# A change to a kernel

A Trainium2 kernel in raw Bass. Each change is traced through the code before it is run; then its result is given, and at the end why.

## The inputs

From the reference program:

~~~python
kernel_name = 'mk_macaron_d1_jaxref_r8_ac37a9'
_drawn_inputs = setup_inputs
def setup_inputs(seed: int=0):
    np.random.seed(seed)
    _w = jnp.asarray
    def _L0_attn_setup():
        import jax, jax.numpy as jnp
        import numpy as np
        D_MODEL = 128
        NUM_HEADS = 16
        D_K = D_MODEL // NUM_HEADS
        BATCH, SEQ = (2, 256)
        key = jax.random.key(seed)
        k = jax.random.split(key, 5)
        std = np.sqrt(2.0 / (D_MODEL + D_MODEL)).astype(np.float32)
        return {'x': jax.random.normal(k[0], (BATCH, SEQ, D_MODEL), dtype=jnp.float32), 'WQ': jax.random.normal(k[1], (D_MODEL, D_MODEL), dtype=jnp.float32) * std, 'WK': jax.random.normal(k[2], (D_MODEL, D_MODEL), dtype=jnp.float32) * std, 'WV': jax.random.normal(k[3], (D_MODEL, D_MODEL), dtype=jnp.float32) * std, 'WO': jax.random.normal(k[4], (D_MODEL, D_MODEL), dtype=jnp.float32) * std}
    _L0_attn_in = _L0_attn_setup()
    def _L0_ffn_setup():
        import jax, jax.numpy as jnp
        import numpy as np
        B, T, D, H, E, TOPK = (2, 256, 128, 256, 8, 2)
        key = jax.random.key(seed)
        ks = jax.random.split(key, 5)
        s_in = 1.0 / np.sqrt(D)
        s_hid = 1.0 / np.sqrt(H)
        return {'x': jax.random.normal(ks[0], (B, T, D), dtype=jnp.float32), 'gate_w': jax.random.normal(ks[1], (E, D), dtype=jnp.float32) * s_in, 'w1': jax.random.normal(ks[2], (E, H, D), dtype=jnp.float32) * s_in, 'w2': jax.random.normal(ks[3], (E, D, H), dtype=jnp.float32) * s_hid, 'w3': jax.random.normal(ks[4], (E, H, D), dtype=jnp.float32) * s_in}
    _L0_ffn_in = _L0_ffn_setup()
    _d = {'L0_attn_x': _L0_attn_in['x'], 'L0_attn_WQ': _L0_attn_in['WQ'], 'L0_attn_WK': _L0_attn_in['WK'], 'L0_attn_WV': _L0_attn_in['WV'], 'L0_attn_WO': _L0_attn_in['WO'], 'L0_ffn_gate_w': _L0_ffn_in['gate_w'], 'L0_ffn_w1': _L0_ffn_in['w1'], 'L0_ffn_w2': _L0_ffn_in['w2'], 'L0_ffn_w3': _L0_ffn_in['w3']}
    _x0 = _d['L0_attn_x']
    _d['L0_attn_x'] = jax.random.normal(jax.random.fold_in(jax.random.key(seed), 1), (16, 256, 128), dtype=_x0.dtype)
    del _x0
    return _d
def setup_inputs(seed=0):
    import zlib
    import numpy as np
    out = dict(_drawn_inputs(seed))
    spreads = {}
    factors = {}
    for name, (base, spread) in spreads.items():
        noise = np.random.default_rng([zlib.crc32(name.encode()), seed]).standard_normal(out[name].shape)
        drawn = base * np.exp(spread * noise) if base else spread * noise
        out[name] = jnp.asarray(drawn.astype(out[name].dtype))
    for name, factor in factors.items():
        out[name] = (out[name] * factor).astype(out[name].dtype)
    return out
~~~

## The kernel

This version passes the check below. Parts that the changes do not touch are left out, as marked.

~~~python
from contextlib import ExitStack
import numpy as np
import concourse.bass as bass
from concourse import mybir
F32 = mybir.dt.float32
F16 = mybir.dt.float16
BF16 = mybir.dt.bfloat16
I32 = mybir.dt.int32
ALU = mybir.AluOpType
ACT = mybir.ActivationFunctionType
AX = mybir.AxisListType
P = 128
D = 128
SEQ = 256
HEADS, DK = 16, 8
E, HID = 8, 256
TILES = 4
GTOK = TILES * P
CHUNKS = E * HID // P
LAG = 3
HG = 4
PAIRS = 8
HALF = 64
# ... lines 24 to 28 left out
SLOTS = 256
# ... lines 30 to 32 left out
RT = (24, 20)
# ... lines 34 to 36 left out
NT = tuple((2 * n * P + E * (SLOTS - 1)) // SLOTS for n in RT)
LOOPS = tuple((n - LAG) // 4 for n in NT)
# ... lines 39 to 46 left out
Y_TILE = (0, NT[0])
# ... lines 48 to 52 left out
D_Y = 2
# ... lines 54 to 59 left out
def freed(n):
    return n + 1
def done(n, depth=0):
    return n + 1 + depth
def build_macaron(nc, x_in, w_up1, w_up3, w_down, w_small, out, batches):
    groups = batches * SEQ // GTOK
# ... lines 66 to 71 stand in the diff
        def sb(name, shape, dt):
            return ctx.enter_context(nc.sbuf_tensor(name, shape, dt))
        def sem(name):
            return ctx.enter_context(nc.semaphore(name))
        X = sb("X", [P, groups * TILES * D], F32)
# ... lines 77 to 88 left out
        ident_b = sb("ident_b", [P, P], BF16)
        causal = sb("causal", [P, 4, P], BF16)
# ... lines 91 to 96 left out
        before = sb("before", [P, E, E], F32)
# ... lines 98 to 134 left out
        qksplit = sb("qksplit", [P, 2, 4, GTOK], F16)
        zc = sb("zc", [P, 2, 2, PAIRS, GTOK], F16)
# ... lines 137 to 140 left out
        negmax_t = sb("negmax_t", [P, 2, SEQ], F16)
# ... lines 142 to 167 left out
        bank = ctx.enter_context(nc.psum_tensor("bank", [P, 8, 512], F32))
        B_H1, B_H3, B_T = 0, 2, 5
        B_Y = 4, 7
        B_S, B_ST, B_O = 0, 2, 5
# ... lines 172 to 184 left out
        consts = sem("consts")
# ... lines 186 to 192 left out
        m0_freed = sem("m0_freed")
# ... lines 194 to 207 left out
        y_copied = sem("y_copied")
# ... lines 209 to 231 left out
        s_reduced = sem("s_reduced")
        m_combined = sem("m_combined")
        clamp_done = sem("clamp_done")
        m_placed = sem("m_placed")
        st_ready = sem("st_ready")
# ... lines 237 to 239 left out
        m1_ready = sem("m1_ready")
        m1_freed = sem("m1_freed")
        oh_done = sem("oh_done")
        ol_done = sem("ol_done")
# ... lines 244 to 249 stand in the diff
        held = sem("held")
        def hold(eng, what, value):
            eng.wait_ge(what, value)
            eng.sem_inc(held, 1)
        def no_use(eng, use, count):
            if count is m1_freed:
                eng.wait_ge(m1_freed, use)
                eng.wait_ge(m1_ready, use + 1)
            eng.sem_inc(count, 1)
        def unit_count(s, k):
            return s * (RT[0] // D_YG)
        CONSTS = 23
        block = ctx.enter_context(nc.Block())
        M0_ATT = 1
        LOOP0, FIRST = 2, 10
        ROUTED = FIRST + 2
# ... lines 266 to 272 left out
        def m0_use(g, which=0):
            if isinstance(g, int) and (g < 2 or g == 2 and which < 3):
                return M0_ATT + 4 * g + which
            if isinstance(g, int) and g == groups - 1 and which == 3:
                return M0_ATT + 42
            return M0_ATT + 6 * g - 6 + which + (2 if which == 3 else 0)
# ... lines 279 to 287 stand in the diff
            return io_use(s, q, LOOPS[s] + (1 if q < LAG else 0))
        def q_dense(s, e):
            return (Q_DENSE[s] + e) % 4
        def x_free(s, i):
            if isinstance(i, int) and i == 0:
# ... lines 293 to 300 left out
        def b_ok(b):
            return not isinstance(b, int) or b < batches
        def G_ok(g):
            return not isinstance(g, int) or g < groups
        AHEAD = 4
        def score_bank(b, q, u):
            k = AHEAD + u
# ... lines 308 to 315 stand in the diff
            return m1_use(b) + 2
        M1_TAIL = m1_use(batches)
        @block.sync
        def _(sp):
            xv = x_in.rearrange("(t p) d -> p t d", p=P)
            Xv = X[:, :].rearrange("p (t d) -> p t d", d=D)
            for g in range(groups):
                sp.dma_start(Xv[:, g * TILES:(g + 1) * TILES, :], xv[:, g * TILES:(g + 1) * TILES, :])\
                    .then_inc(x_loaded[g], 16)
                if g == 0:
                    sp.dma_start(wsmall_f[:, :], w_small).then_inc(small_loaded, 16)
            def fill(k):
                sp.dma_start(sorted_x[k].rearrange("(t p) d -> p t d", p=P),
                             zeros[:, :].unsqueeze(1).broadcast_to([P, rows[k] // P, 2 * D])).then_inc(zeroed[k], 16)
# ... lines 330 to 333 left out
            sp.wait_ge(consts, 1)
# ... lines 335 to 340 left out
                             [:, bass.ds(i, 1)].rearrange("p a u d -> p (a u) d")).then_inc(xg_loaded[q], 16)
            def store(s, q, j):
                i = 4 * j + q
                hold(sp, y_copied, done(Y_TILE[s] + i, D_Y))
# ... lines 345 to 350 stand in the diff
                    for q in range(D_IO):
                        load(s, q, j)
                with sp.Fori(2, LOOPS[s]) as j:
                    for q in range(D_IO):
                        load(s, q, j)
                        store(s, q, j - 2)
                for q in range(D_IO):
                    if q < LAG:
                        load(s, q, LOOPS[s])
# ... lines 360 to 388 stand in the diff
            def finished(t, n):
                sp.dma_start(ov[:, t:t + n, :], Xv[:, t:t + n, :]).then_inc(out_done, 16)
            for m in range(BLOCKS[1]):
                if m > 0:
                    sp.wait_ge(x_sum, 2 * (RT[0] + TILES * m))
                    finished(TILES * (m - 1), TILES)
                sp.wait_ge(y_added, done(Y_DENSE[1] + E * m + E - 1, D_Y))
                finished(D0[1] + 2 * m, 2)
            sp.wait_ge(out_done, 16 * (2 * BLOCKS[1] - 1))
        @block.gpsimd
        def _(pool):
            ps = nc.gpsimd
            ps.memset(zeros[:, :], 0.0).then_inc(consts, 1)
            ps.memset(minus_half[:, :], -0.5).then_inc(consts, 1)
            ps.memset(ident[:, :], 0.0).then_inc(consts, 1)
            pool.wait_ge(consts, 3)
            ps.affine_select(out=ident[:, :], in_=ident[:, :], compare_op=ALU.not_equal, fill=1.0, base=0,
                             pattern=[[-1, P]], channel_multiplier=1).then_inc(consts, 1)
# ... lines 407 to 440 left out
            def layer_norm(n):
                hold(pool, ln_mean, TILES * (n + 1))
                ps.tensor_scalar(var_eps[:, :], meanvar[:, :, 1], EPS, None, ALU.add).then_inc(eps_added, 1)
                pool.wait_ge(eps_added, done(n))
                ps.tensor_tensor(rstd[:, :], var_eps[:, :], minus_half[:, :], ALU.pow).then_inc(rstd_done, 1)
            def route_norm(s, g, buf):
                n = GROUPS * s + g
                hold(pool, r_mean, TILES * (n + 1))
                ps.tensor_scalar(r_var_eps[:, buf, :], r_meanvar[:, buf, :, 1], EPS, None, ALU.add)\
                    .then_inc(r_eps_added, 1)
                pool.wait_ge(r_eps_added, done(n))
                ps.tensor_tensor(r_rstd[:, buf, :], r_var_eps[:, buf, :], minus_half[:, :], ALU.pow)\
                    .then_inc(r_rstd_done, 1)
# ... lines 454 to 467 left out
            def gather(s, t):
# ... lines 469 to 479 left out
            def gather_at(t, buf):
# ... lines 481 to 484 left out
                for k in range(2):
                    ps.indirect_dma_start(
                        out=yg[:, buf, k, :], out_offset=None, in_=sorted_y[0],
                        in_offset=bass.IndirectOffsetOnAxis(ap=row_now[:, buf, k:k + 1], axis=0))\
                        .then_inc(gathered[buf], 16)
# ... lines 490 to 497 left out
            for t in range(D_YG):
                gather(0, t)
            def clamp(b, q):
                hold(pool, m_combined, done(b))
                ps.tensor_scalar(negmax_h[:, q % 2],
# ... lines 503 to 521 stand in the diff
                            batch_pace(b, u)
                            scatter(1, (first + n) // 2, ks=[(first + n) % 2])
            clamp(0, 0)
            for b in range(LOOP0):
                step(b, b, b // 2, gathers=add_units(0, b))
            with pool.Fori(0, 2) as i:
                for q in range(LOOP0, LOOP0 + 4):
                    step(4 * i + q, q, 2 * i + q // 2, gathers=add_units(i, q),
                         route=(2 * i + q // 2 - 1, q // 2 % 2) if q % 2 else None)
            sent = 0
            for b in range(FIRST, batches):
                moments = () if b < ROUTED else (5, 6, 6, 7) if b == ROUTED else (0, 1, 1, 2, 3, 4, 5, 5, 6, 7)
                step(b, b % 4, b // 2, scores=b + 1 < batches, ln=b // 2 + 2 < groups,
                     route=(b // 2 - 1, b // 2 % 2) if b % 2 else None, scatters=(sent, moments))
# ... lines 536 to 543 left out
        def _(act):
            s_ = nc.scalar
# ... lines 546 to 567 left out
            def transposed(g):
                act.wait_ge(m0_ready, done(m0_route(g)))
                s_.activation(xth[:, 0].rearrange("p a b -> p (a b)"), bank[:, B_M0, :].bitcast(F16),
                              ACT.Copy).then_inc(m0_freed, 1)
            def tanh(n, t0, count):
                act.wait_ge(gate_diff, n + 1)
                s_.activation(top[:, 5, t0:t0 + count], top[:, 4, t0:t0 + count], ACT.Tanh, scale=0.5 / WSCALE)\
                    .then_inc(gate_tanh, 1)
# ... lines 576 to 607 left out
            def experts(s, beside=None, dense_next=False):
                def four(j, last=False):
# ... lines 610 to 671 left out
            def q_high(G, par):
                act.wait_ge(m0_ready, done(m0_use(G, 1)))
                s_.activation(qksplit[:, par, 1, :], bank[:, B_M0, :], ACT.Copy, scale=1.0 / WSCALE)\
                    .then_inc(m0_hi, 1)
            def k_high(G, par):
                act.wait_ge(m0_ready, done(m0_use(G, 2)))
                s_.activation(qksplit[:, par, 2, :], bank[:, B_M0, :], ACT.Copy, scale=1.0 / WSCALE)\
                    .then_inc(m0_hi, 1)
            def v_copy(G, par):
                act.wait_ge(m0_ready, done(m0_use(G, 3)))
                s_.activation(vaug[:, par, :, :, 0:DK],
                             bank[:, B_M0, :].rearrange("p (t h d) -> p t h d", t=TILES, d=DK),
                             ACT.Copy, scale=1.0 / WSCALE).then_inc(m0_freed, 1)
            def o_copy(b, q, half):
                act.wait_ge(pv_done, done(4 * b + 2 * half + 1, D_PT))
                s_.activation(ot[:, q % 2, 2 * half:2 * half + 2, :].rearrange("p a b -> p (a b)"),
                             bank[:, B_O, :], ACT.Copy).then_inc(o_copied, 1)
            def max_copy(b, q, use):
                act.wait_ge(m1_ready, done(use))
                if not isinstance(b, int) or b > 1:
# ... lines 692 to 704 stand in the diff
            def step(b, q, G, prev=True, route=None):
                for u in range(PAIRS):
                    hg = u // 2
                    if u % 2 == 0:
                        act.wait_ge(pv_done, freed(4 * b + hg))
# ... lines 710 to 724 stand in the diff
                        else:
# ... lines 726 to 761 stand in the diff
                for q in range(LOOP0, LOOP0 + 4):
                    step(4 * i + q, q, 2 * i + q // 2, route=2 * i + q // 2 - 1 if q % 2 else None)
            for b in range(FIRST, batches):
                step(b, b % 4, b // 2, route=b // 2 - 1 if b % 2 else None)
# ... lines 766 to 780 left out
        def _(dve):
# ... lines 782 to 796 left out
            def normalise(n, t, tile):
                if t == 0:
                    dve.wait_ge(rstd_done, done(n))
                v_.tensor_scalar(xn[:, t, :], x_tile(tile), meanvar[:, t, 0:1], rstd[:, t:t + 1],
                                 ALU.subtract, ALU.mult).then_inc(xn_done, 1)
            def x_low(n_hi, use, par):
                dve.wait_ge(m0_hi, done(n_hi))
                v_.tensor_tensor(xl[:, par, :], bank[:, B_M0, :], xh[:, par, :], ALU.subtract)\
                    .then_inc(m0_freed, 1)
            def hi_use(g):
                return 3 * g
            def row_stats(g, buf, tiles):
                for t in tiles:
                    v_.bn_stats(r_stats[:, buf, t, :], x_tile(TILES * g + t)).then_inc(r_stated, 1)
            def row_means(s, g, buf):
# ... lines 812 to 823 stand in the diff
            def rows_low(s, g):
                dve.wait_ge(xs_hi, GROUPS * s + g + 1)
                sl = bass.ds(TILES * g, TILES)
# ... lines 827 to 832 left out
            def logits(g):
                dve.wait_ge(m0_ready, done(m0_route(g) + 1))
                v_.tensor_copy(logit[:, bass.ds(TILES * g, TILES), :],
                               bank[:, B_M0, 0:TILES * E].rearrange("p (a b) -> p a b", b=E))\
                    .then_inc(m0_freed, 1)
# ... lines 838 to 847 left out
            def first(src, peak, which, hot, t0, n):
# ... lines 849 to 922 left out
            def add(s, t, buf, uses):
                dve.wait_ge(gathered[buf], 32 * (unit_count(s, buf) + uses + 1))
                tile = R0[s] + t
                for k in range(2):
                    v_.scalar_tensor_tensor(x_tile(tile), yg[:, buf, k, :],
                                            weight[:, s, k, bass.ds(tile, 1)],
                                            x_tile(tile), ALU.mult, ALU.add).then_inc(x_sum, 1)
                    dve.wait_ge(x_sum, 2 * (RT[0] * s + t) + k + 1)
# ... lines 931 to 944 left out
            def experts(s, beside=None, dense_next=False):
                def four(j, last=False):
                    for u in range(4):
                        i = 4 * j + u + LAG
                        low_part(U_TILE[s] + i - 1, (u + LAG - 1) % 4)
                        product(U_TILE[s] + i, (u + LAG) % 4)
                        if beside and isinstance(j, int):
                            beside(i)
# ... lines 953 to 1010 left out
            def q_low(G, par):
                dve.wait_ge(m0_hi, done(3 * G + 1))
                v_.scalar_tensor_tensor(qksplit[:, par, 0, :], bank[:, B_M0, :], 1.0 / WSCALE,
                                        qksplit[:, par, 1, :], ALU.mult, ALU.subtract).then_inc(m0_freed, 1)
            def k_low(G, par):
# ... lines 1016 to 1025 stand in the diff
                part = negmax[:, q % 2].rearrange("p h a s -> p s (h a)")
                v_.tensor_tensor(part[:, 1, :], part[:, 1, :], part[:, 2, :], ALU.min).then_inc(m_combined, 1)
            def o_norm(b, u0, qb):
                use = u0 + qb
                view = bank[:, B_M1, :].rearrange("p (h r) -> p h r", r=32)
                dve.wait_ge(m1_ready, done(use))
                v_.reciprocal(rden[:, qb, :], view[:, :, DK]).then_inc(rden_done, 1)
                dve.wait_ge(rden_done, 2 * (b - 1) + qb + 1)
                v_.tensor_tensor(on[:, qb, :].rearrange("p (h d) -> p h d", d=DK), view[:, :, 0:DK],
                                 rden[:, qb, :].unsqueeze(2).broadcast_to([P, HEADS, DK]), ALU.mult)\
                    .then_inc(m1_freed, 1)
            def o_low(b):
                dve.wait_ge(oh_done, b)
                v_.tensor_tensor(ol[:, :], bank[:, B_M1, 0:SEQ], oh[:, :], ALU.subtract).then_inc(m1_freed, 1)
            def x_add(b, u0, tail=False):
                dve.wait_ge(m1_ready, done(u0 + (3 if tail else 4)))
# ... lines 1042 to 1080 stand in the diff
                            logits(route)
                    if isinstance(b, int) and b == ROUTED:
                        if k == 0:
                            dve.wait_ge(m0_freed, m0_route(GATED - 1) + 2)
# ... lines 1085 to 1091 left out
                        if k == 6:
                            tile_experts(1)
                        if k == 7:
                            weights(1, 1, 0, RT[1])
# ... lines 1096 to 1111 stand in the diff
                else:
                    no_use(dve, max_use(b) + 1, m1_freed)
                    no_use(dve, max_use(b) + 2, m1_freed)
            def attention_norm(g):
                for t in range(TILES):
                    ln_stat(g, t, TILES * g + t)
# ... lines 1118 to 1148 stand in the diff
                for q in range(LOOP0, LOOP0 + 4):
                    step(4 * i + q, q, 2 * i + q // 2, adds=add_units(i, q),
                         route=2 * i + q // 2 - 1 if q % 2 else None, buf=q // 2 % 2)
            for b in range(FIRST, batches):
# ... lines 1153 to 1157 left out
            dve.wait_ge(m1_freed, M1_TAIL + 4)
            statistics(1, GROUPS - 1, GROUPS % 2)
            normalise_rows(1, GROUPS - 1, GROUPS % 2)
            def last_group(slot):
                if slot == 3:
                    rows_low(1, GROUPS - 1)
                if slot == 6:
                    logits(GROUPS - 1)
                    dve.wait_ge(m0_freed, m0_route(GROUPS - 1) + 2)
# ... lines 1167 to 1173 left out
            def late_adds(unit):
                t, odd = divmod(unit - 8, 2)
# ... lines 1176 to 1185 left out
        def _(pe):
            t_ = nc.tensor
            pe.sem_inc(y_ready, D_HID)
            pe.sem_inc(pv_done, D_PT)
            def x_transpose(n, use):
                pe.wait_ge(xn_done, TILES * (n + 1))
                if not isinstance(use, int) or use > 0:
                    pe.wait_ge(m0_freed, use)
                for t in range(TILES):
                    last = t_.transpose(bank[:, B_M0, t * P:(t + 1) * P], xn[:, t, :], ident[:, :])
                last.then_inc(m0_ready, 1)
# ... lines 1197 to 1228 left out
            def transpose_rows(g):
                pe.wait_ge(xs_lo, GROUPS + g + 1)
                pe.wait_ge(m0_freed, m0_route(g))
                transposes(bank[:, B_M0, :].bitcast(F16), g).then_inc(m0_ready, 1)
# ... lines 1233 to 1312 left out
            def experts(s, beside=None, dense_next=False):
                def four(j, last=False):
# ... lines 1315 to 1373 left out
            pe.wait_ge(m0_freed, M0_ATT)
            WQ, WK, WV, WO = (slice(k * D, (k + 1) * D) for k in range(4))
            def project(G, par, which):
                use = m0_use(G, 1 + which)
                pe.wait_ge(m0_freed, use)
# ... lines 1379 to 1381 left out
                else:
                    for t in range(TILES):
                        toks = slice(t * P, (t + 1) * P)
                        last = split_product(bank[:, B_M0, toks], xh[:, par, toks], xl[:, par, toks],
                                             wsh[:, WV], wsl[:, WV])
# ... lines 1387 to 1409 stand in the diff
                par, e = (q // 2) % 2, q % 2
                if u == 0:
                    pe.wait_ge(m_placed, 32 * (b + 1))
                pe.wait_ge(exp_done, freed(PAIRS * b + u))
# ... lines 1414 to 1419 left out
            def score_t_masks():
# ... lines 1421 to 1423 left out
                last.then_inc(st_ready, 1)
            def max_transpose(b, q, use):
                pe.wait_ge(clamp_done, done(b))
                if not isinstance(use, int) or use > 0:
                    pe.wait_ge(m1_freed, use)
                dst = bank[0:HEADS, B_M1, :].bitcast(F16)
                for qb in range(2):
                    last = t_.transpose(dst[:, qb * P:(qb + 1) * P], negmax_h[:, q % 2, qb, :], ident_h[:, :])
                last.then_inc(m1_ready, 1)
            def values(b, q, hg):
                v = 4 * b + hg
                par, e = (q // 2) % 2, q % 2
# ... lines 1436 to 1439 left out
                buf = pt[:, hg]
# ... lines 1441 to 1449 left out
            def o_back(b, q, u0, qb):
                use = u0 + qb
                pe.wait_ge(o_copied, done(2 * (b - 1) + 1, D_O))
                pe.wait_ge(m1_freed, use)
                for hg in range(HG):
                    last = t_.transpose(bank[:, B_M1, hg * P:(hg + 1) * P],
                                        ot[:, (q - 1) % 2, hg, qb * P:(qb + 1) * P], ident[:, :])
                last.then_inc(m1_ready, 1)
            def o_transpose(use):
                pe.wait_ge(m1_freed, use)
                for qb in range(2):
                    last = t_.transpose(bank[:, B_M1, qb * P:(qb + 1) * P], on[:, qb, :], ident[:, :])
                last.then_inc(m1_ready, 1)
            def o_project(use):
                pe.wait_ge(m1_freed, use)
# ... lines 1465 to 1468 left out
            def step(b, q, G, prev=True, route=None):
                par = (q // 2 + 1) % 2
                for u in range(PAIRS):
                    ahead = score_bank(b, q, u)
                    if ahead is not None:
                        score_products(*ahead, G + 1 if ahead[1] % 2 == 0 else None)
                    score_t_products(b, q, u)
# ... lines 1476 to 1514 stand in the diff
                            for use in (max_use(b) + 1, max_use(b) + 2):
# ... lines 1516 to 1539 stand in the diff
                for q in range(LOOP0, LOOP0 + 4):
                    step(4 * i + q, q, 2 * i + q // 2, route=2 * i + q // 2 - 1 if q % 2 else None)
            for b in range(FIRST, batches):
                step(b, b % 4, b // 2, route=b // 2 - 1 if b % 2 else None)
# ... lines 1544 to 1548 left out
            pe.wait_ge(exp_done, done(PAIRS * batches - 1, D_ST))
            pe.wait_ge(m1_freed, M1_TAIL + 4)
# ... lines 1551 to 1564 left out
def kernel(L0_attn_x, L0_attn_WQ, L0_attn_WK, L0_attn_WV, L0_attn_WO, L0_ffn_gate_w, L0_ffn_w1,
# ... lines 1566 to 1569 left out
    batches, seq, d = x.shape
# ... lines 1571 to 1583 left out
~~~

## The check

Each version is built for the chip and then run in the instruction-level simulator with its race detector on. The run must end, and the outputs must be finite and agree with the reference within bounds. A version can fail by a data race, a semaphore race, a deadlock, NaN or inf, wrong values, a read of memory that it has not written, or a refusal by the build. The simulator fills memory that was never written with NaN and refuses most reads of bytes that still belong to an earlier tile.

## Change 1, to the kernel above

~~~diff
--- before.py
+++ after.py
@@ -66,6 +66,7 @@
     assert groups == GROUPS and batches == 2 * GROUPS
     rows = [n * SLOTS for n in NT]
     sorted_x = [nc.dram_tensor(f"sorted_x{k}", (rows[k], 2 * D), F16, kind="Internal").ap() for k in range(2)]
+    qk_rows = [nc.dram_tensor(f"qk_rows{k}", (P, 4, GTOK), F16, kind="Internal").ap() for k in range(2)]
     sorted_y = [nc.dram_tensor(f"sorted_y{k}", (rows[k], D), F32, kind="Internal").ap() for k in range(2)]
     ctx = ExitStack()
     with ctx:
@@ -244,6 +245,7 @@
         rden_done = sem("rden_done")
         on_done = sem("on_done")
         x_attn = sem("x_attn")
+        qk_stored = sem("qk_stored")
         zc_done = [sem("zc_done0"), sem("zc_done1")]
         vaug_set = sem("vaug_set")
         out_done = sem("out_done")
@@ -279,9 +281,10 @@
         def rounds(eng, s, four):
             for j in range(EARLY_ROUNDS[s]):
                 four(j)
-            with eng.Fori(EARLY_ROUNDS[s], LOOPS[s] - 1) as j:
+            with eng.Fori(EARLY_ROUNDS[s], LOOPS[s] - LATE_ROUNDS[s]) as j:
                 four(j)
-            four(LOOPS[s] - 1, last=True)
+            for j in range(LOOPS[s] - LATE_ROUNDS[s], LOOPS[s]):
+                four(j, last=j == LOOPS[s] - 1)
         def io_use(s, q, j):
             return (LOOPS[0] + (1 if q < LAG else 0) if s else 0) + j
         def io_all(s, q):
@@ -308,8 +311,13 @@
             seq, pos = (b + 1, q + 1) if k < PAIRS else (b + 2, q + 2)
             return None if isinstance(seq, int) and seq >= batches else (seq, pos, k % PAIRS)
         EARLY_ROUNDS = (0, 2)
+        LATE_ROUNDS = (2, 1)
         def v_at(b):
-            return 4 if isinstance(b, int) and b == ROUTED else 2
+            return 6 if isinstance(b, int) and b == ROUTED else 3
+        def late(b):
+            return 2 if isinstance(b, int) and b == 0 else 0
+        def score_banks(n):
+            return B_S if n % 2 == 0 else B_ST
         def m1_use(b):
             return 5 * b - 1
         def max_use(b):
@@ -345,6 +353,39 @@
                 sp.dma_start(sorted_y[s].rearrange("(t u p) d -> p t u d", p=P, u=2)
                              [:, bass.ds(i, 1)].rearrange("p a u d -> p (a u) d"), yb[:, q])\
                     .then_inc(y_stored[q], 16)
+            def keep_products(g, par):
+                hold(sp, m0_freed, m0_use(g, 2) + 1)
+                for half in range(2):
+                    if not isinstance(g, int) or g > 1:
+                        hold(sp, zc_done[half], 48 * (g - 1))
+                sp.dma_start(qk_rows[par], qksplit[:, par]).then_inc(qk_stored, 16)
+            def stack(g, par, half):
+                hold(sp, qk_stored, 16 * (g + 1))
+                if not isinstance(g, int) or g > 1:
+                    hold(sp, st_ready, done(PAIRS * (2 * g - 3) + 4 * half + 3))
+                src = qk_rows[par].rearrange("(h i) c t -> i c h t", i=2 * DK)
+                pairs = slice(4 * half, 4 * half + 4)
+                for r, parts in enumerate((slice(1, 3), slice(1, 4, 2), slice(0, 3, 2))):
+                    for side in range(2):
+                        part = (parts.start, (parts.start + (parts.step or 1)))[side]
+                        sp.dma_start(zc[r:P:8, par, side, pairs, :], src[:, part, pairs, :])\
+                            .then_inc(zc_done[half], 16)
+            def place_max(b, q):
+                hold(sp, m1_freed, (max_use(b - 1) + 1) if not isinstance(b, int) or b > 0 else 1)
+                e = q % 2
+                for a in range(2):
+                    r = HALF * (a + 1) - 1
+                    sp.dma_start(zc[r:r + 1, (q // 2) % 2, 0, :, e * SEQ:(e + 1) * SEQ],
+                                 negmax_t[a:HEADS:2, q % 2, :]).then_inc(m_placed, 16)
+            def step(b, q, G):
+                fresh = q % 2 == 1 and G_ok(G + 2)
+                if fresh:
+                    keep_products(G + 2, (q // 2) % 2)
+                    stack(G + 2, (q // 2) % 2, 0)
+                if b_ok(b + 1):
+                    place_max(b + 1, q + 1)
+                if fresh:
+                    stack(G + 2, (q // 2) % 2, 1)
             def experts(s):
                 sp.wait_ge(scattered[s], 16 * 2 * RT[s])
                 for j in range(2):
@@ -360,29 +401,26 @@
                     store(s, q, LOOPS[s] - 2)
                 for q in range(D_IO):
                     store(s, q, LOOPS[s] - 1)
+                    if s == 0 and q == 1:
+                        keep_products(0, 0)
+                    if s == 0 and q == 2:
+                        sp.wait_ge(consts, CONSTS)
+                        for half in range(2):
+                            stack(0, 0, half)
                 for q in range(LAG):
                     store(s, q, LOOPS[s])
-            experts(0)
-            sp.wait_ge(consts, CONSTS)
-            def stack(g, par):
-                hold(sp, m0_freed, m0_use(g, 2) + 1)
-                for half in range(2):
-                    if not isinstance(g, int) or g > 0:
-                        hold(sp, zc_done[half], 192 * g)
-                for hp in range(PAIRS):
-                    if not isinstance(g, int) or g > 1:
-                        hold(sp, st_ready, PAIRS * (2 * g - 3) + hp + 1)
-                    rows = qksplit[16 * hp:16 * hp + 16, par]
-                    for r, parts in enumerate((rows[:, 1:3], rows[:, 1:4:2], rows[:, 0:3:2])):
-                        sp.dma_start(zc[r:P:8, par, :, hp, :], parts).then_inc(zc_done[hp // 4], 16)
-            stack(0, 0)
-            stack(1, 1)
-            stack(2, 0)
+            keep_products(1, 1)
+            for half in range(2):
+                stack(1, 1, half)
+            place_max(0, 0)
+            for b in range(LOOP0):
+                step(b, b, b // 2)
             fill(1)
             with sp.Fori(0, 2) as i:
-                stack(2 * i + 3, 1)
-                stack(2 * i + 4, 0)
-            stack(groups - 1, 1)
+                for q in range(LOOP0, LOOP0 + 4):
+                    step(4 * i + q, q, 2 * i + q // 2)
+            for b in range(FIRST, batches):
+                step(b, b % 4, b // 2)
             sp.wait_ge(pv_done, done(4 * batches - 1, D_PT))
             experts(1)
             ov = out.rearrange("(t p) d -> p t d", p=P)
@@ -503,19 +541,23 @@
                                  negmax[:, q % 2].rearrange("p h a s -> p s (h a)")[:, 0:2, :],
                                  -MLIMIT, MLIMIT, ALU.max, ALU.min).then_inc(clamp_done, 1)
             def step(b, q, G, scores=True, ln=True, gathers=(), route=None, scatters=(None, ())):
-                for t, buf, _ in gathers:
-                    if isinstance(b, int):
-                        gather(0, t)
-                    else:
-                        gather_at(t, buf)
-                if route is not None:
-                    route_norm(1, *route)
+                for n in range(2):
+                    if n < len(gathers):
+                        t, buf, _ = gathers[n]
+                        if isinstance(b, int):
+                            gather(0, t)
+                        else:
+                            gather_at(t, buf)
+                    if n == 0 and route is not None:
+                        route_norm(1, *route)
+                if q % 2 == 0 and ln and not late(b):
+                    layer_norm(G + 2)
                 first, moments = scatters
                 for slot in range(PAIRS):
                     if slot == 3:
                         if scores:
                             clamp(b + 1, q + 1)
-                        if q % 2 == 0 and ln:
+                        if q % 2 == 0 and ln and late(b):
                             layer_norm(G + 2)
                     for n, u in enumerate(moments):
                         if u == slot:
@@ -692,13 +734,6 @@
                     act.wait_ge(m_placed, 32 * (b - 1))
                 s_.activation(negmax_t[0:HEADS, q % 2, :], bank[0:HEADS, B_M1, :].bitcast(F16)[:, 0:SEQ],
                               ACT.Copy).then_inc(m1_freed, 1)
-            def place_max(b, q, use):
-                hold(act, m1_freed, use + 1)
-                e = q % 2
-                for a in range(2):
-                    r = HALF * (a + 1) - 1
-                    s_.dma_start(zc[r:r + 1, (q // 2) % 2, 0, :, e * SEQ:(e + 1) * SEQ],
-                                 negmax_t[a:HEADS:2, q % 2, :]).then_inc(m_placed, 16)
             def o_high(use):
                 act.wait_ge(m1_ready, done(use))
                 s_.activation(oh[:, :], bank[:, B_M1, 0:SEQ], ACT.Copy).then_inc(oh_done, 1)
@@ -710,15 +745,17 @@
                     act.wait_ge(st_ready, done(PAIRS * b + u))
                     s_.activation(pt[:, hg, (u % 2) * 768:(u % 2 + 1) * 768].rearrange("p (a n) -> p a n", a=2),
                                   bank[:, B_ST:B_ST + 2, 0:384], ACT.Exp, scale=SM_SCALE).then_inc(exp_done, 1)
-                    if u == 1 and prev:
+                    if u == 0 and prev:
                         o_copy(b - 1, q - 1, 1)
                     if q % 2 == 1 and G_ok(G + 2):
                         if u == 1:
                             q_high(G + 2, (q // 2) % 2)
                         if u == 3:
                             k_high(G + 2, (q // 2) % 2)
-                    if q % 2 == 0 and u == v_at(b) + 1 and G_ok(G + 1):
+                    if q % 2 == 0 and u == v_at(b) and G_ok(G + 1):
                         v_copy(G + 1, (q // 2 + 1) % 2)
+                    if isinstance(b, int) and b == ROUTED and u == 3:
+                        tanh(1, 0, RT[1])
                     if u == 4:
                         if b_ok(b + 1):
                             max_copy(b + 1, q + 1, max_use(b))
@@ -726,36 +763,33 @@
                             no_use(act, max_use(b), m1_freed)
                         if route is not None:
                             rows_high(1, route)
-                    if isinstance(b, int) and b == ROUTED and u == 3:
-                        tanh(1, 0, RT[1])
                     if u == 5:
-                        if b_ok(b + 1):
-                            place_max(b + 1, q + 1, max_use(b))
                         if prev:
                             o_high(m1_use(b) + 3)
-                    if u == 6:
                         o_copy(b, q, 0)
-                        if route is not None:
-                            transposed(route)
-                    if q % 2 == 0 and u == 7 and G_ok(G + 2):
+                    if q % 2 == 0 and u == 5 + late(b) and G_ok(G + 2):
                         x_high(m0_use(G + 2), (q // 2) % 2)
+                    if u == 6 and route is not None:
+                        transposed(route)
             def first_groups(slot):
-                if slot == NT[0] - 2:
+                first = NT[0] - 6
+                if slot == first:
                     x_high(m0_use(0), 0)
-                if slot == NT[0] - 1:
+                if slot == first + 1:
                     q_high(0, 0)
-                if slot == NT[0]:
+                if slot == first + 2:
                     k_high(0, 0)
-                if slot == NT[0] + 1:
+                if slot == first + 3:
                     v_copy(0, 0)
-                if slot == NT[0] + 2:
+                if slot == first + 4:
                     x_high(m0_use(1), 1)
+                if slot == first + 5:
+                    q_high(1, 1)
+                if slot == first + 6:
+                    k_high(1, 1)
             act.wait_ge(vaug_set, 2)
             experts(0, first_groups)
-            q_high(1, 1)
-            k_high(1, 1)
             max_copy(0, 0, 0)
-            place_max(0, 0, 0)
             step(0, 0, 0, prev=False)
             step(1, 1, 0)
             with act.Fori(0, 2) as i:
@@ -812,12 +846,12 @@
                 for t in range(TILES):
                     hold(dve, r_stated, TILES * (GROUPS * s + g) + t + 1)
                     v_.bn_aggr(r_meanvar[:, buf, t, :], r_stats[:, buf, t, :]).then_inc(r_mean, 1)
-            def normalise_rows(s, g, buf):
+            def normalise_rows(s, g, buf, tiles=range(TILES)):
                 n = GROUPS * s + g
                 dve.wait_ge(r_rstd_done, done(n))
                 if not isinstance(n, int) or n > 0:
                     dve.wait_ge(xs_lo, n)
-                for t in range(TILES):
+                for t in tiles:
                     v_.tensor_scalar(r_xn[:, t, :], x_tile(TILES * g + t),
                                      r_meanvar[:, buf, t, 0:1], r_rstd[:, buf, t:t + 1], ALU.subtract, ALU.mult)\
                         .then_inc(r_xn_done, 1)
@@ -1016,10 +1050,10 @@
                 dve.wait_ge(m0_hi, done(3 * G + 2))
                 v_.scalar_tensor_tensor(qksplit[:, par, 3, :], bank[:, B_M0, :], 1.0 / WSCALE,
                                         qksplit[:, par, 2, :], ALU.mult, ALU.subtract).then_inc(m0_freed, 1)
-            def row_max(b, q, k):
+            def row_max(b, q, k, b0=B_S):
                 dve.wait_ge(s_ready, done(PAIRS * b + k))
                 v_.tensor_reduce(negmax[:, q % 2, k],
-                                 bank[:, B_S:B_S + 2, 0:384].rearrange("p a (s k) -> p a s k", k=P),
+                                 bank[:, b0:b0 + 2, 0:384].rearrange("p a (s k) -> p a s k", k=P),
                                  AX.X, ALU.max, negate=True).then_inc(s_reduced, 1)
             def combine_max(b, q):
                 dve.wait_ge(s_reduced, done(PAIRS * b + PAIRS - 1, D_S))
@@ -1042,39 +1076,40 @@
                 v_.scalar_tensor_tensor(x_tile(2 * (b - 1), 2), bank[:, B_M1, 0:2 * D], 1.0 / WSCALE,
                                         x_tile(2 * (b - 1), 2), ALU.mult, ALU.add).then_inc(m1_freed, 1)
             def step(b, q, G, prev=True, adds=(), route=None, buf=None):
-                first = isinstance(b, int) and b == 0
+                first = late(b) > 0
+                odd = q % 2 == 1
                 for k in range(PAIRS):
                     ahead = score_bank(b, q, k)
                     if ahead is not None:
                         row_max(*ahead)
                     if k == 3 and b_ok(b + 1):
                         combine_max(b + 1, q + 1)
+                    if prev and k == 1:
+                        o_norm(b, m1_use(b), 0)
                     if prev and k == 3:
-                        o_norm(b, m1_use(b), 0)
-                    if prev and k == 4:
                         o_norm(b, m1_use(b), 1)
                     if prev and k == 6:
                         o_low(b)
-                    if q % 2 == 1 and G_ok(G + 2):
-                        if k == 1:
-                            q_low(G + 2, (q // 2) % 2)
-                        if k == 3:
-                            k_low(G + 2, (q // 2) % 2)
                     if first and k in (1, 2):
                         for t in (2 * k - 2, 2 * k - 1):
                             add(0, t, t, 0)
-                    if k in (3, 5) and len(adds) > (k == 5):
-                        add(0, *adds[k == 5])
+                    if odd and G_ok(G + 2):
+                        if k == 2:
+                            q_low(G + 2, (q // 2) % 2)
+                        if k == 4:
+                            k_low(G + 2, (q // 2) % 2)
+                    moments = (6, 7) if odd else (5, 7) if first else (2, 5)
+                    if k in moments and len(adds) > moments.index(k):
+                        add(0, *adds[moments.index(k)])
                     if route is not None:
                         if k == 0:
                             dve.wait_ge(m1_freed, m1_use(b - 1) + 5)
-                            row_stats(route, buf, range(0, 2))
-                        if k == 1:
-                            row_stats(route, buf, range(2, TILES))
+                            row_stats(route, buf, range(TILES))
+                            row_means(1, route, buf)
                         if k == 2:
-                            row_means(1, route, buf)
-                        if k == 4:
-                            normalise_rows(1, route, buf)
+                            normalise_rows(1, route, buf, range(2))
+                        if k == 3:
+                            normalise_rows(1, route, buf, range(2, TILES))
                         if k == 5:
                             rows_low(1, route)
                         if k == 7:
@@ -1096,16 +1131,18 @@
                     if q % 2 == 0 and G_ok(G + 2):
                         n = G + 2
                         tile = TILES * (G + 2)
-                        if k - 2 * first in (1, 2):
-                            for t in (0, 1) if k - 2 * first == 1 else (2, 3):
+                        if k == (3 if first else 0):
+                            for t in range(TILES):
                                 ln_stat(n, t, tile + t)
-                        if k - 2 * first == 2:
+                        if k == (4 if first else 1):
                             for t in range(TILES):
                                 ln_mean_of(n, t)
-                        if k - first in (5, 6):
-                            for t in (0, 1) if k - first == 5 else (2, 3):
+                        if k == (6 if first else 4):
+                            for t in range(TILES):
                                 normalise(n, t, tile + t)
-                if q % 2 == 0 and G_ok(G + 2):
+                        if k == 6 and not first:
+                            x_low(hi_use(G + 2), m0_use(G + 2), (q // 2) % 2)
+                if first:
                     x_low(hi_use(G + 2), m0_use(G + 2), (q // 2) % 2)
                 if prev:
                     x_add(b, m1_use(b))
@@ -1118,31 +1155,35 @@
                 for t in range(TILES):
                     ln_mean_of(g, t)
             def first_groups(slot):
-                if slot == NT[0] - 4:
+                first = NT[0] - 8
+                if slot == first:
                     dve.wait_ge(xd_sum, E * BLOCKS[0])
                     dve.wait_ge(y_added, done(E * BLOCKS[0] - 1, D_Y))
                     attention_norm(0)
-                if slot == NT[0] - 3:
+                if slot == first + 1:
                     for t in range(TILES):
                         normalise(0, t, t)
-                if slot == NT[0] - 2:
+                if slot == first + 2:
                     x_low(hi_use(0), m0_use(0), 0)
-                if slot == NT[0] - 1:
+                if slot == first + 3:
                     q_low(0, 0)
+                if slot == first + 4:
                     attention_norm(1)
                     k_low(0, 0)
+                if slot == first + 5:
+                    for t in range(TILES):
+                        normalise(1, t, TILES + t)
+                if slot == first + 6:
+                    x_low(hi_use(1), m0_use(1), 1)
+                if slot == first + 7:
+                    q_low(1, 1)
             experts(0, first_groups)
-            for t in range(TILES):
-                normalise(1, t, TILES + t)
-            x_low(hi_use(1), m0_use(1), 1)
-            dve.wait_ge(y_copied, done(Y_TILE[0] + NT[0] - 1, D_Y))
-            q_low(1, 1)
             k_low(1, 1)
             for k in range(PAIRS):
-                row_max(0, 0, k)
+                row_max(0, 0, k, score_banks(k))
             combine_max(0, 0)
             for k in range(AHEAD):
-                row_max(1, 1, k)
+                row_max(1, 1, k, score_banks(k))
             step(0, 0, 0, prev=False, adds=add_units(0, 0))
             step(1, 1, 0, adds=add_units(0, 1))
             with dve.Fori(0, 2) as i:
@@ -1387,23 +1428,24 @@
                 last.then_inc(m0_ready, 1)
             def side(a):
                 return slice(HALF * a, HALF * (a + 1))
-            def score_products(b, q, u, G_z=None):
+            def score_products(b, q, u, G_z=None, b0=B_S, spare=0):
                 par, e = (q // 2) % 2, q % 2
                 if G_z is not None and u % 4 == 0:
-                    pe.wait_ge(zc_done[u // 4], 192 * (G_z + 1))
-                pe.wait_ge(s_reduced, freed(PAIRS * b + u))
+                    pe.wait_ge(zc_done[u // 4], 96 * (G_z + 1))
+                if not spare or PAIRS * b + u > spare:
+                    pe.wait_ge(s_reduced, freed(PAIRS * b + u) - spare)
                 for qb in range(2):
                     q0 = e * SEQ + qb * P
                     for a in range(2):
                         rows = slice(HALF * a, HALF * (a + 1) - 1)
-                        t_.matmul(bank[:, B_S + a, qb * P:(qb + 1) * P + qb * P],
+                        t_.matmul(bank[:, b0 + a, qb * P:(qb + 1) * P + qb * P],
                                   zc[rows, par, 0, u, q0:q0 + P], zc[rows, par, 1, u, e * SEQ:q0 + P],
                                   start=qb == 0, stop=False, skip_group_check=True)
             def causal_ends(dst):
                 return dst[:, 0:384].rearrange("p (s k) -> p s k", k=P)[:, 0:3:2, :]
-            def score_masks():
+            def score_masks(b0=B_S):
                 for a in range(2):
-                    last = t_.matmul(causal_ends(bank[:, B_S + a, :]), ident_b[:, :], causal[:, 0:2, :],
+                    last = t_.matmul(causal_ends(bank[:, b0 + a, :]), ident_b[:, :], causal[:, 0:2, :],
                                      start=False, stop=True, skip_group_check=True)
                 last.then_inc(s_ready, 1)
             def score_t_products(b, q, u):
@@ -1476,39 +1518,33 @@
                     if ahead is not None:
                         score_masks()
                     score_t_masks()
-                    if q % 2 == 1 and u in (0, 2) and G_ok(G + 2):
+                    if u == 0 and prev:
+                        values(b - 1, q - 1, 3)
+                    if q % 2 == 1 and u in (1, 3) and G_ok(G + 2):
                         project(G + 2, (q // 2) % 2, u // 2)
                     if isinstance(b, int) and b == ROUTED and u == 2:
                         sums(1)
                     if q % 2 == 0 and u == v_at(b) and G_ok(G + 1):
                         project(G + 1, par, 2)
-                    if u == 1 and prev:
-                        values(b - 1, q - 1, 3)
-                    if u == 2 and prev:
-                        o_back(b, q, m1_use(b), 0)
-                    if u == 3:
-                        values(b, q, 0)
-                        if prev:
-                            o_back(b, q, m1_use(b), 1)
+                    if u in (1, 3) and prev:
+                        o_back(b, q, m1_use(b), u // 2)
                     if u == 4:
                         if b_ok(b + 1):
                             max_transpose(b + 1, q + 1, max_use(b))
                         else:
                             pe.wait_ge(m1_freed, max_use(b))
                             no_use(pe, max_use(b), m1_ready)
-                    if u == 5:
-                        if prev:
-                            o_transpose(m1_use(b) + 3)
-                        values(b, q, 1)
-                    if route is not None:
-                        if u == 6:
-                            transpose_rows(route)
-                        if u == 7:
+                    if u == 5 and prev:
+                        o_transpose(m1_use(b) + 3)
+                    if q % 2 == 0 and u == 5 + late(b) and G_ok(G + 2):
+                        x_transpose(G + 2, m0_use(G + 2))
+                    if u == 6 and route is not None:
+                        transpose_rows(route)
+                    if u in (2, 4, 6):
+                        values(b, q, u // 2 - 1)
+                    if u == 7:
+                        if route is not None:
                             gate(route)
-                    if u == 7:
-                        values(b, q, 2)
-                        if q % 2 == 0 and G_ok(G + 2):
-                            x_transpose(G + 2, m0_use(G + 2))
                         if prev:
                             o_project(m1_use(b) + 4)
                         else:
@@ -1516,24 +1552,26 @@
                                 pe.wait_ge(m1_freed, use)
                                 no_use(pe, use, m1_ready)
             def first_groups(slot):
-                if slot == NT[0] - 2:
+                first = NT[0] - 6
+                if slot == first:
                     x_transpose(0, m0_use(0))
-                if NT[0] - 1 <= slot <= NT[0] + 1:
-                    project(0, 0, slot - (NT[0] - 1))
-                if slot == NT[0] + 2:
+                if first < slot <= first + 3:
+                    project(0, 0, slot - first - 1)
+                if slot == first + 4:
                     x_transpose(1, m0_use(1))
+                if first + 4 < slot <= first + 6:
+                    project(1, 1, slot - first - 5)
             experts(0, first_groups)
-            pe.wait_ge(y_copied, done(Y_TILE[0] + NT[0] - 1, D_Y))
-            for which in range(2):
-                project(1, 1, which)
-            pe.wait_ge(vaug_set, 2)
             for k in range(PAIRS):
-                score_products(0, 0, k, 0)
-                score_masks()
-            max_transpose(0, 0, 0)
+                score_products(0, 0, k, 0, score_banks(k), 1)
+                score_masks(score_banks(k))
             for k in range(AHEAD):
-                score_products(1, 1, k)
-                score_masks()
+                score_products(1, 1, k, None, score_banks(k), 1)
+                score_masks(score_banks(k))
+                if k == 1:
+                    pe.wait_ge(vaug_set, 2)
+                    pe.wait_ge(y_copied, done(Y_TILE[0] + NT[0] - 1, D_Y))
+                    max_transpose(0, 0, 0)
             step(0, 0, 0, prev=False)
             step(1, 1, 0)
             with pe.Fori(0, 2) as i:
~~~

### Trace

1. The hunks in order.
   - New DRAM tensors `qk_rows0/1`, each (128, 4, 512) F16, and new semaphore `qk_stored`.
   - `LATE_ROUNDS = (2, 1)` unrolls the last rounds.
   - `v_at` becomes 3 or 6, and `late` and `score_banks` are new.
   - SP gets `keep_products`, a new `stack(g, par, half)`, `place_max` and `step`. `keep_products(0,0)` and `stack(0,0,half)` move into the tail of `experts(0)`.
   - Pool: gathers, `route_norm` and `layer_norm` are reordered.
   - ACT: `place_max` leaves, `o_copy` and `x_high` move, and `first_groups` starts earlier.
   - DVE: moments move, and `row_max` takes a bank.
   - PE: `zc_done` target is 96 per group, `spare` is added, the prologue scores alternate banks 0-1 and 2-3, and values and projections move.

2. Loop coverage. NT[0] = (6144+2040)//256 = 31, so LOOPS[0] = 7. Unrolled rounds j = 5, 6 give `i = 4 * j + u + LAG` = 23..30 on DVE. DVE `first_groups` uses 23..30 and `k_low(1, 1)` follows. PE and ACT use 25..31; the old code used slots up to 33 there. Pairing: x(0) at 25 on all three, q(0) 26, k(0) 27, v(0) 28, x(1) 29, q(1) 30, k(1) 31 or just after. It closes.

3. New copies. `"(h i) c t -> i c h t"` has i = 16 and h = 8. A piece is [16, 4, 512] on both sides. Part pairs are (1,2), (1,3), (0,2), equal to the removed slices. `zc[r:P:8, ...]` names 16 partitions in dim 0. Each half issues 3*2 DMAs, so 96 per group, and PE waits `96 * (G_z + 1)`. Shapes and totals agree.

4. Does a `zc` refill overwrite live data? `stack(g, ., half)` for g = 2 holds `st_ready` at 8*1+3+1 = 12 or 16, the last score_t readers of group 0. For g = 4 the count is 8*5+4 = 44, again the last reader of group 2's half 0. Closed.

5. Is `48 * (g - 1)` too small to protect `qk_rows`? A group adds 96 per half, so g = 2 asks only 48. But `keep_products(2)` also holds `m0_freed` past `k_low(2)` of step 1. PE projected k(2) at u = 3 of step 1, after waiting `zc_done[0]` ≥ 192 (step 0, u = 4, G_z = 1) and `zc_done[1]` ≥ 192 (step 1, u = 0). So the reads of stack(0) and stack(1) ended. The weak number does no harm here. The same chain covers ACT overwriting `qksplit`.

6. Are successive stacks ordered on `zc_done`? The removed code had `hold(sp, zc_done[half], 192 * g)` for g > 0. The new `stack` holds only `qk_stored` and, for g > 1, `st_ready`. For g = 2, `st_ready` 12 follows PE's wait on 192, so group 1 had landed. For g = 1 neither the `st_ready` hold nor the `zc_done` hold of `keep_products` exists, both being guarded by g > 1.

7. Follow g = 0 and 1. SP issues the six DMAs of stack(0,0,0) and the six of stack(0,0,1), then more stores. `keep_products(1, 1)` holds `m0_freed` at `m0_use(1,2)+1`, fed by PE `project(1,1,1)`, ACT `k_high(1,1)` and DVE `k_low(1,1)`. None of these waits on `zc_done`: PE's first such wait is in `score_products(0, 0, 0, 0, ...)`, after `experts(0, first_groups)`. Then `qk_stored` ≥ 32 says the two row stores landed, not the twelve stack DMAs. Stack(1,1,0) is issued with `.then_inc(zc_done[half], 16)`.

8. PE waits `zc_done[0]` ≥ 96 for group 0. Its increments can come from stack(0) (96) or from stack(1) (another 96), with no edge from the wait to the issue of stack(1). Does the shared SP queue order them? The Trainium skill's DMA page says completion is not FIFO per issuing engine, and that with two DMAs in flight sharing one semaphore a wait can pass before the first has fully landed. So a mix such as 80 from group 0 and 16 from group 1 meets the wait while a group 0 row of `zc` is missing. `zc_done[1]` at u = 4 is the same. This is an unordered wait.

9. `qk_stored` and `m_placed`. Each `keep_products(g)` follows SP's own hold of `16 * g` in the stack before it. `place_max(b+1)` holds m1_freed at `max_use(b)+1`; that max_transpose comes after PE's wait `m_placed` ≥ 32(b+1) at u = 0. Both are ordered, unlike `zc_done`.

10. Prologue banks. Product n ≥ 2 waits `s_reduced` ≥ n, which with the one initial credit implied by `freed` means reductions 0..n-2 are done, right for two buffers. n = 12 in step 0 waits 13, so reduction 11 in banks 2-3 is done before `score_t_products(0,0,0)` writes them. n = 0, 1 skip the wait; banks 0-3 were last read in `experts(0)`, whose closing PE lines are left out.

11. M0 and M1 order. Even step of the loop: v(G+1) is 6G+6 with M0_ATT = 1, x(G+2) is 6G+7; PE issues them at u = 3 and 5. Odd step: q, k at u = 1, 3 and the route uses at 6, 7. M1: `o_back` u = 1, 3, max u = 4, `o_transpose` 5, `o_project` 7. `o_copy(b-1,1)` at ACT u = 0 follows `values(b-1,.,3)` on PE at u = 0. In step 12, `sums` at u = 2 precedes v at 6. Order holds.

12. Pool `layer_norm` before `clamp`: DVE makes the means at k = 1 and normalises at k = 4, while combine is k = 3. No cycle is seen. The tiles for `ln_stat` at k = 0 depend on `add_units`, whose body is left out.

13. Weighing. The certain structural fault is the lost order between stack(0) and stack(1) on both `zc_done` semaphores. The possible stale read of `zc` is its consequence. The factor 48 is covered by other edges. The remaining doubt is whether the detector treats DMAs of one queue as ordered; the removed hold suggests that it does not. The forecast is a semaphore race at PE's first wait on `zc_done[0]` ≥ 96.

Verdict before the run: it fails with a semaphore race (chance of passing: 30 in 100).

### Result

The version deadlocked.

~~~text
DeadlockException: Deadlock detected!
simulate(): machine quiescent with 5 timeline(s) still parked — deadlock:
  Core 0: ACT waits for DVE, DVE waits for PE, PE waits for SP, SP waits for ACT.
  The program has branches, so an instruction said to be still to come may never run.
  Core 0: ACT is stuck at I-1669 (EventSemaphore, just before kernel.py:637): prod_done (Sem142) is 32 and must be >= 33. DVE I-3782 (TensorScalarPtr, kernel.py:955) would add 1, but comes 2 instructions after I-3780, where DVE is stuck; 83 more instructions would add to it.
  Core 0: DVE is stuck at I-3780 (EventSemaphore, just before kernel.py:955): h3_ready (Sem140) is 30 and must be >= 31. PE I-7524 (Matmult, kernel.py:1241) would add 1, but comes 10 instructions after I-7513, where PE is stuck; 67 more instructions would add to it.
  Core 0: PE is stuck at I-7513 (EventSemaphore, just before kernel.py:1297): xg_loaded0 (Sem167) is 0 and must be >= 16. SP I-332 (DMACopy, kernel.py:348) would add 16, but comes 152 instructions after I-76, where SP is stuck; 3 more instructions would add to it.
  Core 0: SP is stuck at I-76 (EventSemaphore, just before kernel.py:361): m0_freed (Sem131) is 1 and must be >= 8. ACT I-1871 (Activation, kernel.py:724) would add 1, but comes 124 instructions after I-1669, where ACT is stuck; 36 more instructions would add to it.
  ... the rest is left out
~~~

## Trying a fix

SP waits for `m0_freed` >= 8 and finds 1. `m0_use(1, 2) + 1` is 8, so this is `keep_products(1, 1)`; `keep_products(0, 0)` would have asked for 4. PE finds `xg_loaded0` at 0: no load has run. The diff removes the call `experts(0)` on SP and never restores it, so SP starts group 1 before any load, while PE, DVE and ACT wait ahead of their experts and cannot free M0. The repair must call `experts(0)` just before `keep_products(1, 1)`, since its tail holds group 0's copies. Step 8's race would come next; `48 * (g - 1)` also counts only part of a group. Holding `96 * g` from group 1, before `keep_products` stores, orders every later stack after the increments already counted.

~~~diff
--- before.py
+++ after.py
@@ -357,6 +357,6 @@
                 hold(sp, m0_freed, m0_use(g, 2) + 1)
                 for half in range(2):
-                    if not isinstance(g, int) or g > 1:
-                        hold(sp, zc_done[half], 48 * (g - 1))
+                    if not isinstance(g, int) or g > 0:
+                        hold(sp, zc_done[half], 96 * g)
                 sp.dma_start(qk_rows[par], qksplit[:, par]).then_inc(qk_stored, 16)
             def stack(g, par, half):
@@ -410,4 +410,5 @@
                 for q in range(LAG):
                     store(s, q, LOOPS[s])
+            experts(0)
             keep_products(1, 1)
             for half in range(2):
~~~

All loads of `experts(0)` are issued before its last stores, and `k_low(0, 0)` at slot 27 needs no later store, so the inner `keep_products(0, 0)` should pass. The new hold waits only for DMAs that SP issued earlier, 96 per half and group, so it cannot close a cycle. The risk is a second fault in the moved prologue or steps, none of which has run yet; several of their bodies are left out. Chance of passing: 66 in 100.

The patched version passed the check.

The run confirms that the restored call ends the deadlock; the patched version was not run on a chip. The holds of `96 * g` were not tested alone and likely add more order than needed: on a chip "Step 8's race would come next" is likely false, since `qk_stored` likely already orders the stacks. The holds give up the overlap of group 1's row store with group 0's stack.

## Why change 1 failed

The deciding rule comes from the message and the code: a wait never ends when an increment that it needs depends, directly or through other engines, on work that comes later on the waiting engine's own path. Before the change SP's own call `experts(0)` stood ahead of its first `stack`, so the loads were issued before any hold on M0. A chip would hang too (not run): the Trainium skill's page on debugging hangs names unsatisfiable semaphore waits as a cause of hangs.

The trace in hindsight. Step 7 went wrong: "SP issues the six DMAs of stack(0,0,0)". It assumed that SP still calls `experts(0)`. The hunk prints `-            experts(0)` with no `+` line for it, and step 1 listed only a move into "the tail of `experts(0)`". Writing out SP's top-level calls gives `keep_products(1, 1)` as the first one after the definition of `experts`. Step 7 checked the feeders of its hold only against `zc_done`, not against the loads.

Steps 8 and 13, the words "not the twelve stack DMAs" in step 7 and "unlike `zc_done`" in step 9 are weak for a chip as well. The store `sp.dma_start(qk_rows[par], qksplit[:, par])` has 128 partitions on both sides, so it likely uses all 16 DMA engines. The Trainium skill's DMA page says that a semaphore increment lands only after every earlier write from that engine. `qk_stored` ≥ 32 then implies that the earlier stack(0) writes have landed before stack(1) is issued. Step 8 cited the page's non-FIFO warning and left out this rule. The patched version adds holds on `zc_done`, so its pass does not settle whether step 8's race existed.

To carry over. When a hunk moves work into a helper and deletes lines around it, list each engine's top-level calls after the change and confirm that the helper is still called, before analysing what its body orders.
